# A change to a kernel

A Trainium2 kernel in raw Bass. Each change is traced through the code before it is run; then its result is given, and at the end why.

## The inputs

From the reference program:

~~~python
kernel_name = 'mk_conv_preact_d2_conv_nchw32_r4_3a4aba'
~~~

The reference program's inputs, by name, type and shape:

~~~text
x: float32 [8, 32, 128, 128]
L0_conv_weight: float32 [32, 32, 3, 3]
L0_conv_bias: float32 [32]
L1_conv_weight1: float32 [32, 32, 36]
L1_conv_weight2: float32 [32, 32, 36]
~~~

## The kernel

This version passes the check below. Parts that the changes do not touch are left out, as marked.

~~~python
from contextlib import ExitStack
import numpy as np
import concourse.bass as bass
from concourse import mybir
F32 = mybir.dt.float32
F16 = mybir.dt.float16
I32 = mybir.dt.int32
ALU = mybir.AluOpType
ACT = mybir.ActivationFunctionType
AX = mybir.AxisListType
ABSMAX = bass.bass_isa.ReduceOp.absmax
B, C, IMG = 8, 32, 128
P = 128
QUADS = 4
BLK = IMG // 2
COLS = BLK * BLK
PAD = BLK + 2
BANK = 512
ROWS = BANK // BLK
UNITS = 4
UBANKS = 2
UCOLS = UBANKS * BANK
UROWS = UBANKS * ROWS
SLOTS = 3
A_ROWS = [0, 2 * ROWS + 1, 4 * ROWS + 1, 6 * ROWS + 1, BLK]
H_ROWS = [0, ROWS + 1, 2 * ROWS + 1, 4 * ROWS + 1, 6 * ROWS + 1, BLK]
C1_BANKS = [0, 2, 4, 6, 7, 8]
C1_PARTS = len(C1_BANKS) - 1
H_PIECES = len(H_ROWS) - 1
ACT_STATS = 1
TAPS = 9
KEEP_H, KEEP_LAST_H, KEEP_Q, KEEP_A = 8, 24, 18, 22
KSIZE = 36
GN_MEMBERS = 2 * QUADS
IN_MEMBERS = QUADS
MAXV = 127.0
ROUND = 12582912.0
GN_EPS = 1e-5
IN_EPS = 1e-5
SLOPE = 0.2
WMAX_STEP = 17
ACT_SCALE = 256.0
W_SCALE = 1024.0
def disco_psi():
    h, w, cutoff, nr, nphi = 64, 64, 0.02, 6, 7
    r_max = int(np.floor(cutoff * (min(h, w) - 1)))
    iy, ix = np.meshgrid(np.arange(-r_max, r_max + 1), np.arange(-r_max, r_max + 1), indexing="ij")
    y, x = iy * (1.0 / (h - 1)), ix * (1.0 / (w - 1))
# ... lines 49 to 53 left out
    for j in range(1, nr):
        rad = np.maximum(0.0, 1.0 - np.abs(r - j * dr) / dr) * inside
        for k in range(nphi):
            d = np.abs(np.mod(phi - k * dphi + np.pi, 2.0 * np.pi) - np.pi)
            basis.append(rad * np.maximum(0.0, 1.0 - d / dphi))
    return np.stack(basis).astype(np.float32)
def shape_constants():
    p = np.arange(P)
    quad, ch = p // C, p % C
    same_group = (ch[:, None] // 2 == ch[None, :] // 2)
    same_channel = (ch[:, None] == ch[None, :])
    gn_mask = (np.arange(GN_MEMBERS)[None, :] == (quad + QUADS * (ch % 2))[:, None])
    in_mask = (np.arange(IN_MEMBERS)[None, :] == quad[:, None])
    plain, scaled = [1.0, 1.0, 1.0], [1.0, 1.0 / ACT_SCALE, 1.0 / ACT_SCALE ** 2]
    masks = np.concatenate([np.kron(gn_mask, plain), np.kron(gn_mask, scaled),
                            np.kron(in_mask, scaled), np.kron(in_mask, plain)], axis=1)
    return np.concatenate([same_group, same_channel, masks], axis=1).astype(np.float32)
def conv_block_kernel(nc, x_d, w0_d, bias_d, w12_d, const_d, out_d):
    psi = disco_psi()
    with ExitStack() as ctx:
        def sb(name, shape, dt):
            return ctx.enter_context(nc.sbuf_tensor(name, shape, dt))
        def sem(name):
            return ctx.enter_context(nc.semaphore(name))
        xs = sb("xs", [P, B * COLS], F32)
        hi = [sb(f"hi{p}", [P, PAD, PAD], F16) for p in range(2)]
        lo = [sb(f"lo{p}", [P, PAD, PAD], F16) for p in range(2)]
        wide = [sb(f"wide{p}", [P, COLS], F32) for p in range(2)]
        scaled = sb("scaled", [P, UCOLS], F32)
        kernels = scaled[0:C, :].bitcast(F16)
        k0 = kernels[:, 0:TAPS * C].rearrange("p (k o) -> p k o", o=C)
        k12 = kernels[:, TAPS * C:5 * TAPS * C].rearrange("p (v k o) -> p v k o", v=4, o=C)
        own0 = sb("own0", [P, 2, 2, C], F16)
        side0 = sb("side0", [P, 2, 2, C], F16)
        vert0 = sb("vert0", [P, 2, 2, C], F16)
        corn0 = sb("corn0", [P, 2, 2, C], F16)
        own12 = sb("own12", [P, 4, 2, 2, C], F16)
        side12 = sb("side12", [P, 4, 2, 2, C], F16)
        vert12 = sb("vert12", [P, 4, 2, 2, C], F16)
        const = sb("const", [P, 2 * P + 6 * (GN_MEMBERS + IN_MEMBERS)], F32)
        bias = sb("bias", [P, 1], F32)
# ... lines 95 to 112 left out
        STAGES = ("x", "x1", "c1", "c2")
        bn = {s: sb(f"bn_{s}", [P, UNITS * UBANKS, 6], F32) for s in STAGES[:-1]}
        bn["c2"] = sb("bn_c2_mixed", [P, 3 * ACT_STATS + 6 * UBANKS * (UNITS - ACT_STATS)], F32)
        c2_sum = sb("c2_sum", [P, ACT_STATS], F32)
        c2_square = sb("c2_square", [P, ACT_STATS], F32)
# ... lines 118 to 127 left out
        def staged(cols):
            nonlocal stage_at
            v = xs[:, stage_at:stage_at + cols]
            stage_at += cols
            return v
        w12 = staged(2 * KSIZE * C)[0:C].rearrange("p (v k o) -> p v k o", v=2, k=KSIZE)
        kern = staged(2 * TAPS * C)[0:C].rearrange("p (v k o) -> p v k o", v=2, k=TAPS)
        kern_s = staged(2 * TAPS * C)[0:C].rearrange("p (v k o) -> p v k o", v=2, k=TAPS)
        w0 = staged(TAPS * C)[0:C]
        w0_s = staged(TAPS * C)[0:C]
        ring = ctx.enter_context(nc.psum_tensor("ring", [P, SLOTS, UBANKS, BANK], F32))
        gathered_gn = ctx.enter_context(nc.psum_tensor("gathered_gn", [P, BANK], F32))
        gathered_in = ctx.enter_context(nc.psum_tensor("gathered_in", [P, BANK], F32))
        gather_ps = {s: (gathered_gn if s in ("x", "x1") else gathered_in)[:, at:at + 3 * members[s]]
                     for s, at in (("x", 0), ("x1", 0), ("c1", 0), ("c2", BANK // 2))}
        gather_w = {s: const[:, 0:P] if s in ("x", "x1") else const[:, P:2 * P] for s in STAGES}
        mask, at = {}, 2 * P
        for s in STAGES:
            mask[s] = const[:, at:at + 3 * members[s]].rearrange("p (j e) -> p j e", e=3)
            at += 3 * members[s]
        small_in = sem("small_in")
        x_in = [sem(f"x_in{par}") for par in range(2)]
        w_step = sem("w_step")
        wmax_done = sem("wmax_done")
        kernels_ready = sem("kernels_ready")
        weights_ready = sem("weights_ready")
        x_summed = sem("x_summed")
        neg_mean_done = sem("neg_mean_done")
        own_x_step = sem("own_x_step")
        gn_wide = [sem(f"gn_wide{par}") for par in range(2)]
        gn_max = sem("gn_max")
        amax_step = sem("amax_step")
        sx_done = sem("sx_done")
        q_step = sem("q_step")
        quant_known = sem("quant_known")
        stat_bn = {s: sem(f"stat_bn_{s}") for s in STAGES}
        stat_step = {s: sem(f"stat_step_{s}") for s in STAGES}
        spread_ready = {s: sem(f"spread_ready_{s}") for s in STAGES}
        gathered = {s: sem(f"gathered_{s}") for s in STAGES}
        moments_ready = {s: sem(f"moments_ready_{s}") for s in STAGES}
        pool_step = {s: sem(f"pool_step_{s}") for s in STAGES}
        centre_ready = sem("centre_ready")
        norm_ready = {s: sem(f"norm_ready_{s}") for s in STAGES}
        q_scaled = sem("q_scaled")
        q_ready = sem("q_ready")
        a_ready = sem("a_ready")
        h_norm = sem("h_norm")
        h_act = sem("h_act")
        h_ready = sem("h_ready")
        a_low = sem("a_low")
        h_low = sem("h_low")
        conv_done = [sem(f"conv{v}_done") for v in range(3)]
        x1_done = sem("x1_done")
        taken = [x1_done] + [sem(f"conv{v}_taken") for v in (1, 2)]
        c2_summed = sem("c2_summed")
        h2_norm = sem("h2_norm")
        h2_act = sem("h2_act")
        out_ready = sem("out_ready")
        stored = sem("stored")
        def hold(eng, semaphore, value):
            eng.wait_ge(semaphore, value)
            eng.nop(nofuse=True)
        def xs_cols(b, u, n=UCOLS):
            return xs[:, bass.ds(b * COLS + u * UCOLS, n)]
        def grid(ap):
            return ap.rearrange("p (r c) -> p r c", c=BLK)
        def inner(tile, u):
            return tile[:, 1 + u * UROWS:1 + (u + 1) * UROWS, 1:1 + BLK]
        def wide_u(par, u):
            return wide[par][:, u * UCOLS:(u + 1) * UCOLS]
        def rows_of(tile, r0, r1):
            return tile[:, 1 + r0:1 + r1, 1:1 + BLK]
        def wide_rows(par, r0, r1):
            return wide[par][:, r0 * BLK:r1 * BLK]
        def slot_ap(n):
            return ring[:, n % SLOTS, :, :].rearrange("p b c -> p (b c)")
        POOL_GN = [*range(2, B, 2), B - 3]
        def x_moments(par):
            return moments_x2 if par else moments["x"]
        FIRST = {1: 0, 0: 4, 2: 8}
        block = ctx.enter_context(nc.Block())
        @block.sync
        def _(sp):
            def load(b, par):
                sp.dma_start(xs_cols(b, 0, COLS), x_d[bass.ds(b, 1), :, :].rearrange("b p n -> (b p) n")
                             ).then_inc(x_in[par], 16)
            sp.dma_start(w12.rearrange("p v k o -> p (v k o)"), w12_d[:, :]).then_inc(small_in, 16)
            sp.dma_start(w0, w0_d[:, :]).then_inc(small_in, 16)
            sp.dma_start(bias[:], bias_d[:, :]).then_inc(small_in, 16)
            sp.dma_start(const[:], const_d[:, :]).then_inc(small_in, 16)
            load(0, 0)
            load(1, 1)
            with sp.Fori(0, B // 2 - 2) as i:
                for par in range(2):
                    sp.wait_ge(x_in[par], 16 * (i + 1))
                    load(2 * i + 2 + par, par)
            sp.wait_ge(kernels_ready, 1)
            for par in range(2):
                sp.wait_ge(x_in[par], 16 * (B // 2 - 1))
                load(B - 2 + par, par)
            with sp.Fori(0, B - 1) as b:
                for half in range(2):
                    sp.wait_ge(out_ready, UNITS * (b + 2) + 2 * half + 2)
                    sp.dma_start(out_d[bass.ds(b, 1), :, 2 * half * UCOLS:2 * (half + 1) * UCOLS]
                                 .rearrange("b p n -> (b p) n"),
                                 xs_cols(b, 2 * half, 2 * UCOLS)).then_inc(stored, 16)
            for u in range(UNITS):
                sp.wait_ge(out_ready, UNITS * (B + 1) + u + 1)
                sp.dma_start(out_d[B - 1, :, u * UCOLS:(u + 1) * UCOLS],
                             xs_cols(B - 1, u)).then_inc(stored, 16)
            sp.wait_ge(stored, 16 * (2 * (B - 1) + UNITS))
        @block.scalar
        def _(act):
            def assemble(kernel, own, side, vert, corn):
                k = kernel.rearrange("p (ty tx) o -> p tx ty o", ty=3)
                last = None
                for qx in range(2):
                    for qy in range(2):
                        q = slice(C * (2 * qx + qy), C * (2 * qx + qy + 1))
                        nc.scalar.copy(own[q, :, :, :], k[:, 1 - qx:3 - qx, 1 - qy:3 - qy, :])
                        dx = -1 if qx else 1
                        nc.scalar.copy(side[q, 1 - qx, :, :], k[:, 1 - dx, 1 - qy:3 - qy, :])
                        dy = -1 if qy else 1
                        last = nc.scalar.copy(vert[q, :, 1 - qy, :], k[:, 1 - qx:3 - qx, 1 - dy, :])
                        if corn is not None:
                            last = nc.scalar.copy(corn[q, 1 - qx, 1 - qy, :], k[:, 1 - dx, 1 - dy, :])
                return last
            def assemble12(v):
                return assemble(k12[:, v, :, :], own12[:, v], side12[:, v], vert12[:, v], None)
            act.wait_ge(kernels_ready, 1)
            assemble(k0, own0, side0, vert0, corn0)
            for v in range(2):
                assemble12(v)
            def gn_x(b, par):
                hold(act, norm_ready["x"], b + 1)
                hold(act, gn_max, b + 1)
                nc.scalar.activation(wide[par][:], xs_cols(b, 0, COLS), ACT.Identity,
                                     bias=gn_shift[:, bass.ds(b, 1)],
                                     scale=gn_scale[:, bass.ds(b, 1)]).then_inc(gn_wide[par], 1)
            def x_sums(b, n, par=0):
                junk = [tile[1][:, 1:1 + BLK, 1:1 + BLK] for tile in (hi, lo)]
                hold(act, x_in[par], 16 * (n + 1) if par == 0 else 16 * (B // 2))
                nc.scalar.activation(junk[0], grid(xs_cols(b, 0, COLS)), ACT.Identity, scale=-1.0 / COLS,
                                     accum_out=x_neg_mean[:, bass.ds(b, 1)]).then_inc(neg_mean_done, 1)
                hold(act, neg_mean_done, n)
                nc.scalar.activation(junk[1], grid(xs_cols(b, 0, COLS)), ACT.Square, bias=x_neg_mean[:, bass.ds(b, 1)],
                                     accum_out=x_square[:, bass.ds(b, 1)]).then_inc(x_summed, 1)
# ... lines 275 to 283 left out
            def quant_affine(b, par, u):
                if u or not isinstance(b, int) or b:
                    hold(act, q_ready, UNITS * b + u)
                nc.scalar.activation(scaled[:], xs_cols(b, u), ACT.Identity,
                                     bias=q_shift[:, bass.ds(b, 1)],
                                     scale=q_scale[:, bass.ds(b, 1)]).then_inc(q_scaled, 1)
            def take1(t, par, n):
                k0, k1 = C1_BANKS[n:n + 2]
                act.wait_ge(conv_done[1], C1_PARTS * t + n + 1)
                bank = k0 % UBANKS
                nc.scalar.copy(wide_rows(par, k0 * ROWS, k1 * ROWS),
                               ring[:, (FIRST[1] + k0 // UBANKS) % SLOTS, bank:bank + k1 - k0, :]
                               .rearrange("p b c -> p (b c)")).then_inc(taken[1], 1)
            def take2(t, par, u):
                act.wait_ge(conv_done[2], UNITS * t + u + 1)
                slot = slot_ap(FIRST[2] + u)
                if u >= ACT_STATS:
                    nc.scalar.copy(wide_u(par, u), slot).then_inc(taken[2], 1)
                    return
                nc.scalar.activation(wide_u(par, u), slot, ACT.Identity, accum_out=c2_sum[:, u:u + 1]
                                     ).then_inc(c2_summed, 1)
                hold(act, c2_summed, ACT_STATS * t + u + 1)
                nc.scalar.activation(slot, slot, ACT.Square, bias=c2_sum[:, u:u + 1], scale=-float(UCOLS),
                                     accum_out=c2_square[:, u:u + 1]).then_inc(taken[2], 1)
            def split_x1(b, par, n):
                r0, r1 = A_ROWS[n:n + 2]
                if n == 0:
                    hold(act, norm_ready["x1"], b + 1)
                hold(act, out_ready, UNITS * b + (r1 - 1) // UROWS + 1)
                x1 = xs[:, bass.ds(b * COLS + r0 * BLK, (r1 - r0) * BLK)]
                nc.scalar.activation(wide_rows(par, r0, r1), x1, ACT.Identity,
                                     bias=shift["x1"][:], scale=scale["x1"][:])
                nc.scalar.activation(rows_of(hi[par], r0, r1), grid(x1), ACT.Identity,
                                     bias=shift["x1"][:], scale=scale["x1"][:]).then_inc(a_ready, 1)
            def norm_h(t, par, n):
                if n == 0:
                    hold(act, norm_ready["c1"], t + 1)
                rows = wide_rows(par, *H_ROWS[n:n + 2])
                nc.scalar.activation(rows, rows, ACT.Identity,
                                     bias=shift["c1"][:], scale=scale["c1"][:]).then_inc(h_norm, 1)
            def high_h(t, par, n):
                r0, r1 = H_ROWS[n:n + 2]
                act.wait_ge(h_act, H_PIECES * t + n + 1)
                nc.scalar.copy(rows_of(hi[par], r0, r1), grid(wide_rows(par, r0, r1))).then_inc(h_ready, 1)
            def norm_h2(t, par, u):
                if u == 0:
                    hold(act, norm_ready["c2"], t + 1)
                nc.scalar.activation(wide_u(par, u), wide_u(par, u), ACT.Identity,
                                     bias=shift["c2"][:], scale=scale["c2"][:]).then_inc(h2_norm, 1)
            def period(t, par, before=True, now=True, after=True):
                other = 1 - par
                if before:
                    norm_h(t - 1, other, 4)
                    high_h(t - 1, other, 3)
                if after:
                    quant_affine(t + 1, other, 0)
                if before:
                    take2(t - 1, other, 0)
                    high_h(t - 1, other, 4)
                    take2(t - 1, other, 1)
                if now:
                    split_x1(t, par, 0)
                if before:
                    take2(t - 1, other, 2)
                if now:
                    split_x1(t, par, 1)
                if before:
                    take2(t - 1, other, 3)
                if now:
                    split_x1(t, par, 2)
                    split_x1(t, par, 3)
                if after:
                    quant_affine(t + 1, other, 1)
                if now:
                    take1(t, par, 0)
                if before:
                    norm_h2(t - 1, other, 0)
                if after:
                    quant_affine(t + 1, other, 2)
                if now:
                    take1(t, par, 1)
                if before:
                    norm_h2(t - 1, other, 1)
                if after:
                    quant_affine(t + 1, other, 3)
                if before:
                    norm_h2(t - 1, other, 2)
                if now:
                    for u in range(2, 5):
                        take1(t, par, u)
                    norm_h(t, par, 0)
                    norm_h(t, par, 1)
                    high_h(t, par, 0)
                    norm_h(t, par, 2)
                    high_h(t, par, 1)
                if before:
                    norm_h2(t - 1, other, 3)
                if now:
                    high_h(t, par, 2)
                    norm_h(t, par, 3)
            act.wait_ge(quant_known, 1)
            act.wait_ge(weights_ready, 1)
            period(-1, 1, before=False, now=False)
            period(0, 0, before=False)
            with act.Fori(0, B // 2 - 1) as i:
                period(2 * i + 1, 1)
                period(2 * i + 2, 0)
            period(B - 1, 1, after=False)
            period(B, 0, now=False, after=False)
        @block.gpsimd
        def _(pool):
            pool.wait_ge(w_step, WMAX_STEP)
            nc.gpsimd.partition_all_reduce(wmax_all[:], wmax[:], P, ABSMAX).then_inc(wmax_done, 1)
            def normalise(s, b, source, eps, mean_unit, scale_ap, shift_ap, offset=None):
                hold(pool, moments_ready[s], b + 1)
                nc.gpsimd.tensor_scalar(var_eps[s][:], source[:, 1:2], 1.0, eps, ALU.mult, ALU.add
# ... lines 400 to 423 left out
            def norm_x1(b):
                normalise("x1", b, moments["x1"], GN_EPS / ACT_SCALE ** 2, ACT_SCALE, scale["x1"][:], shift["x1"][:],
                          offset=bias[:])
            def norm_c(v, t):
                normalise(f"c{v}", t, moments[f"c{v}"], in_eps[:, v - 1:v], ACT_SCALE if v == 1 else 1.0,
                          scale[f"c{v}"][:], shift[f"c{v}"][:])
            def period(t, par, before=True, now=True, after=True):
                if before:
                    norm_c(1, t - 1)
                if now:
                    norm_x1(t)
                if before:
                    norm_c(2, t - 1)
# ... lines 437 to 444 left out
        def _(dve):
            steps = [0]
            def w_link(ins):
                steps[0] += 1
                ins.then_inc(w_step, 1)
                dve.wait_ge(w_step, steps[0])
            for p in range(2):
# ... lines 452 to 500 left out
            def bn_unit(s, b, u, src):
                for h in range(UBANKS):
                    ins = nc.vector.bn_stats(bn[s][:, u * UBANKS + h, :], src(h))
                if u == UNITS - 1:
                    ins.then_inc(stat_bn[s], 1)
            def spread_stats(s, b):
                hold(dve, stat_bn[s], b + 1)
                ins = nc.vector.bn_aggr(own_stat[s][:, 1:3], bn[s][:])
                ins.then_inc(stat_step[s], 1)
                if s == "x1":
                    dve.wait_ge(stat_step[s], 2 * b + 1)
# ... lines 512 to 519 left out
            def group_moments(s, b):
                hold(dve, gathered[s], b + 1)
                nc.vector.bn_aggr(moments[s][:], gather_ps[s]).then_inc(moments_ready[s], 1)
            def x_stats(b, par, i):
                hold(dve, x_in[par], 16 * (i + 1))
                for u in range(UNITS):
                    bn_unit("x", b, u, lambda h: xs[:, bass.ds(b * COLS + u * UCOLS + h * BANK, BANK)])
            def x_spread(b, bn_count):
                hold(dve, stat_bn["x"], bn_count)
                x_members(b, nc.vector.bn_aggr(own_stat["x"][:, 1:3], bn["x"][:]))
            def x_spread_sums(b, n):
                hold(dve, x_summed, n)
                nc.vector.tensor_scalar(own_stat["x"][:, 1:2], x_neg_mean[:, bass.ds(b, 1)], -1.0, None, ALU.mult)
                x_members(b, nc.vector.tensor_scalar(own_stat["x"][:, 2:3], x_square[:, bass.ds(b, 1)], 1.0 / COLS,
                                                     None, ALU.mult))
            def x_members(b, last):
                last.then_inc(own_x_step, 1)
                dve.wait_ge(own_x_step, b + 1)
                nc.vector.tensor_tensor(spread["x"][:], mask["x"],
                                        own_stat["x"][:].unsqueeze(1).to_broadcast([P, GN_MEMBERS, 3]),
                                        ALU.mult).then_inc(spread_ready["x"], 1)
            def x_group(b, par, first=False):
                hold(dve, gathered["x"], b + 1)
                if not first:
                    hold(dve, norm_ready["x"], b - 1)
                nc.vector.bn_aggr(x_moments(par)[:], gather_ps["x"]).then_inc(moments_ready["x"], 1)
            def x_max(b, par, n):
                dve.wait_ge(gn_wide[par], n)
                nc.vector.tensor_reduce(amax[:, bass.ds(b, 1)], wide[par][:], AX.X, ALU.max,
                                        apply_absolute_value=True).then_inc(gn_max, 1)
            nc.vector.memset(amax[:], 0.0).then_inc(gn_max, 1)
            dve.wait_ge(gn_max, 1)
            nc.vector.memset(amax1[:], 0.0).then_inc(gn_max, 1)
            for b in range(2):
                x_stats(b, b, 0)
                x_spread(b, b + 1)
                x_group(b, b, first=True)
            with dve.Fori(0, B // 2 - 2) as i:
                x_stats(2 * i + 3, 1, i + 1)
# ... lines 559 to 577 left out
            dve.wait_ge(q_step, 1)
            nc.vector.tensor_scalar(dequant[:], dequant[:], 1.0 / (MAXV * MAXV), None, ALU.mult)
            nc.vector.tensor_scalar(qmul[:], sx_inv[:], MAXV, None, ALU.mult).then_inc(q_step, 1)
            dve.wait_ge(q_step, 2)
            nc.vector.tensor_scalar(q_scale[:], gn_scale[:], qmul[:], None, ALU.mult).then_inc(out_ready, 2 * UNITS)
            nc.vector.tensor_scalar(q_shift[:], gn_shift[:], qmul[:], None, ALU.mult).then_inc(quant_known, 1)
            def quantise(b, par, u):
                if u == 0 and (not isinstance(b, int) or b >= 2):
                    dve.wait_ge(conv_done[2], UNITS * (b - 1))
                dve.wait_ge(q_scaled, UNITS * b + u + 1)
                nc.vector.tensor_scalar(inner(hi[par], u), grid(scaled[:]), ROUND, -ROUND,
                                        ALU.add, ALU.add).then_inc(q_ready, 1)
            def x1_unit(b, u):
                dve.wait_ge(conv_done[0], UNITS * b + u + 1)
                nc.vector.scalar_tensor_tensor(xs_cols(b, u), slot_ap(FIRST[0] + u), dequant[:], xs_cols(b, u),
                                               ALU.mult, ALU.add).then_inc(x1_done, 1)
            def x1_stats(b, u):
                hold(dve, x1_done, UNITS * b + u + 1)
                bn_unit("x1", b, u, lambda h: xs[:, bass.ds(b * COLS + u * UCOLS + h * BANK, BANK)])
            def low_part(ready, low, rows, b, par, n):
                r0, r1 = rows[n:n + 2]
                dve.wait_ge(ready, (len(rows) - 1) * b + n + 1)
                nc.vector.tensor_tensor(rows_of(lo[par], r0, r1), grid(wide_rows(par, r0, r1)),
                                        rows_of(hi[par], r0, r1), ALU.subtract).then_inc(low, 1)
            def conv1_stats(t, par, n):
                hold(dve, taken[1], C1_PARTS * t + n + 1)
                for k in range(*C1_BANKS[n:n + 2]):
                    ins = nc.vector.bn_stats(bn["c1"][:, k, :], wide_rows(par, k * ROWS, (k + 1) * ROWS))
                if n == C1_PARTS - 1:
                    ins.then_inc(stat_bn["c1"], 1)
            def conv2_stats(t, par, u):
                hold(dve, taken[2], UNITS * t + u + 1)
                if u < ACT_STATS:
                    nc.vector.tensor_scalar(bn["c2"][:, 3 * u + 1:3 * u + 2], c2_sum[:, u:u + 1], 1.0 / UCOLS, None,
                                            ALU.mult)
                    nc.vector.tensor_scalar(bn["c2"][:, 3 * u + 2:3 * u + 3], c2_square[:, u:u + 1],
                                            1.0 / UCOLS ** 2, None, ALU.mult)
                    return
                for k in range(u * UBANKS, (u + 1) * UBANKS):
                    at = 3 * ACT_STATS + 6 * (k - ACT_STATS * UBANKS)
                    ins = nc.vector.bn_stats(bn["c2"][:, at:at + 6], wide_rows(par, k * ROWS, (k + 1) * ROWS))
                if u == UNITS - 1:
                    ins.then_inc(stat_bn["c2"], 1)
            def leaky(src, done):
                nc.vector.scalar_tensor_tensor(src, src, SLOPE, src, ALU.mult, ALU.max).then_inc(done, 1)
            def leaky_h(t, par, n):
                dve.wait_ge(h_norm, H_PIECES * t + n + 1)
                leaky(wide_rows(par, *H_ROWS[n:n + 2]), h_act)
            def leaky_out(t, par, u):
                dve.wait_ge(h2_norm, UNITS * t + u + 1)
                leaky(wide_u(par, u), h2_act)
            def output(t, par, u):
                dve.wait_ge(h2_act, UNITS * t + u + 1)
                nc.vector.scalar_tensor_tensor(xs_cols(t, u), wide_u(par, u), bias[:], xs_cols(t, u),
                                               ALU.add, ALU.add).then_inc(out_ready, 1)
            def period(t, par, before=True, now=True, after=True):
                other = 1 - par
                if after:
# ... lines 636 to 638 left out
                if now:
                    low_part(a_ready, a_low, A_ROWS, t, par, 2)
                if before:
                    group_moments("c2", t - 1)
                if now:
                    low_part(a_ready, a_low, A_ROWS, t, par, 3)
                if after:
                    quantise(t + 1, other, 1)
# ... lines 647 to 677 left out
                if now:
                    low_part(h_ready, h_low, H_ROWS, t, par, 0)
                    leaky_h(t, par, 2)
                    low_part(h_ready, h_low, H_ROWS, t, par, 1)
                if after:
                    x1_stats(t + 1, 1)
                if now:
                    low_part(h_ready, h_low, H_ROWS, t, par, 2)
                    leaky_h(t, par, 3)
                if after:
                    x1_unit(t + 1, 3)
                    x1_stats(t + 1, 2)
                if now:
                    low_part(h_ready, h_low, H_ROWS, t, par, 3)
                if after:
                    x1_stats(t + 1, 3)
                if now:
                    conv2_stats(t, par, 0)
                if after:
                    spread_stats("x1", t + 1)
                if now:
                    leaky_h(t, par, 4)
                if after:
                    group_moments("x1", t + 1)
                if before:
                    leaky_out(t - 1, other, 2)
                if now:
                    low_part(h_ready, h_low, H_ROWS, t, par, 4)
                if before:
                    leaky_out(t - 1, other, 3)
                    output(t - 1, other, 2)
                if after:
                    low_part(a_ready, a_low, A_ROWS, t + 1, other, 0)
                if now:
                    conv2_stats(t, par, 1)
                if before:
                    output(t - 1, other, 3)
                if now:
                    conv2_stats(t, par, 2)
                if after:
                    low_part(a_ready, a_low, A_ROWS, t + 1, other, 1)
                if now:
                    conv2_stats(t, par, 3)
            period(-1, 1, before=False, now=False)
            period(0, 0, before=False)
            with dve.Fori(0, B // 2 - 1) as i:
                period(2 * i + 1, 1)
                period(2 * i + 2, 0)
            period(B - 1, 1, after=False)
            period(B, 0, now=False, after=False)
        @block.tensor
        def _(pe):
            def gather(s, b):
                pe.wait_ge(spread_ready[s], b + 1)
                nc.tensor.matmul(gather_ps[s], gather_w[s], spread[s][:].rearrange("p j e -> p (j e)"),
                                 start=True, stop=True).then_inc(gathered[s], 1)
            def keep_clock(v, b, n):
                wait_slot(v, b, 0)
                for _ in range(n):
                    nc.tensor.matmul(ring[:, FIRST[v] % SLOTS, 0, :], own12[:, 0].rearrange("p x y o -> p (x y o)"),
                                     own12[:].rearrange("p v x y o -> p (v x y o)"), start=True, stop=True)
            def conv_bank(dst, k, parts, corners):
                r = k * ROWS
                def window(tile, dy, dx):
                    return tile[:, 1 + dy + r:1 + dy + r + ROWS, 1 + dx:1 + dx + BLK]
                def out(a, n):
                    return dst[a:a + n, :].rearrange("p (r c) -> p r c", c=BLK)
                own_parts = [(tile, own) for tile, own, _, _ in parts]
                for n, (tile, own) in enumerate(own_parts if corners is not None else own_parts[:-1]):
                    nc.tensor.matmul(out(0, P), own.rearrange("p x y o -> p (x y o)"), window(tile, 0, 0),
                                     start=(n == 0), stop=False)
                for tile, _, side, _ in parts:
                    for px in range(2):
                        nc.tensor.matmul(out(64 * px, 64), side[:, px].rearrange("p y o -> p (y o)"),
                                         window(tile, 0, 1 if px else -1), start=False, stop=False)
                last_tile = parts[-1][0]
                for tile, _, _, vert in parts:
                    for px in range(2):
                        for py in range(2):
                            nc.tensor.matmul(out(C * (2 * px + py), C), vert[:, px, py, :],
                                             window(tile, 1 if py else -1, 0), start=False, stop=False)
                if corners is not None:
                    for px in range(2):
                        for py in range(2):
                            ins = nc.tensor.matmul(out(C * (2 * px + py), C), corners[:, px, py, :],
                                                   window(last_tile, 1 if py else -1, 1 if px else -1),
                                                   start=False, stop=True)
                else:
                    tile, own = own_parts[-1]
                    ins = nc.tensor.matmul(out(0, P), own.rearrange("p x y o -> p (x y o)"), window(tile, 0, 0),
                                           start=False, stop=True)
                return ins
            def wait_slot(v, b, u):
                t = b - 1 if v == 0 else b
                n = FIRST[v] + u - SLOTS
                if n < 0:
                    if not isinstance(t, int) or t >= 1:
                        pe.wait_ge(taken[2], UNITS * (t - 1) + UNITS + n + 1)
                elif n < FIRST[0]:
                    if not isinstance(t, int) or t >= 0:
                        pe.wait_ge(taken[1], C1_PARTS * t + C1_BANKS.index((n + 1) * UBANKS))
                elif n < FIRST[2]:
                    if isinstance(t, int) and t == B - 1:
                        pe.wait_ge(taken[1], C1_PARTS * (t + 1))
                    else:
                        pe.wait_ge(taken[0], UNITS * (t + 1) + n - FIRST[0] + 1)
                else:
                    pe.wait_ge(taken[2], UNITS * t + n - FIRST[2] + 1)
            def conv_half(v, b, par, u, h):
                if h == 0:
                    wait_slot(v, b, u)
                dst = ring[:, (FIRST[v] + u) % SLOTS, h, :]
                k = u * UBANKS + h
                if v == 0:
                    pe.wait_ge(q_ready, UNITS * b + min(u + 1 + h, UNITS))
                    ins = conv_bank(dst, k, [(hi[par], own0[:], side0[:], vert0[:])], corn0[:])
                else:
                    low, rows = (a_low, A_ROWS) if v == 1 else (h_low, H_ROWS)
                    below = min((k + 1) * ROWS, BLK - 1)
                    pe.wait_ge(low, (len(rows) - 1) * b + next(n for n in range(1, len(rows)) if rows[n] > below))
                    c = v - 1
                    ins = conv_bank(dst, k, [(hi[par], own12[:, c], side12[:, c], vert12[:, c]),
                                             (hi[par], own12[:, 2 + c], side12[:, 2 + c], vert12[:, 2 + c]),
                                             (lo[par], own12[:, c], side12[:, c], vert12[:, c])], None)
                if (k + 1 in C1_BANKS) if v == 1 else h == UBANKS - 1:
                    ins.then_inc(conv_done[v], 1)
            def period(t, par, before=True, now=True, after=True):
                other = 1 - par
                if now:
                    for k in range(0, 3):
                        conv_half(1, t, par, *divmod(k, UBANKS))
                if before:
                    gather("c2", t - 1)
                if now:
                    for k in range(3, 8):
                        conv_half(1, t, par, *divmod(k, UBANKS))
                if after:
                    for k in range(0, 3):
                        conv_half(0, t + 1, other, *divmod(k, UBANKS))
                if now:
                    gather("c1", t)
                if after:
                    for k in range(3, 8):
                        conv_half(0, t + 1, other, *divmod(k, UBANKS))
                if now:
                    keep_clock(2, t, KEEP_H if after else KEEP_LAST_H)
                    for k in range(0, 5):
                        conv_half(2, t, par, *divmod(k, UBANKS))
                if after:
                    gather("x1", t + 1)
                if now:
                    for k in range(5, 8):
                        conv_half(2, t, par, *divmod(k, UBANKS))
            with pe.Fori(0, B) as b:
                gather("x", b)
            pe.wait_ge(weights_ready, 1)
            pe.wait_ge(amax_step, 1)
            keep_clock(0, 0, KEEP_Q)
            period(-1, 1, before=False, now=False)
            pe.wait_ge(taken[0], UNITS)
            keep_clock(1, 0, KEEP_A)
            period(0, 0, before=False)
            with pe.Fori(0, B // 2 - 1) as i:
                period(2 * i + 1, 1)
                period(2 * i + 2, 0)
            period(B - 1, 1, after=False)
            period(B, 0, now=False, after=False)
def to_blocks(a):
    b = a.shape[0]
    return a.reshape(b, C, BLK, 2, BLK, 2).transpose(0, 5, 3, 1, 2, 4).reshape(b, P, COLS)
def from_blocks(a):
    b = a.shape[0]
    return a.reshape(b, 2, 2, C, BLK, BLK).transpose(0, 3, 4, 2, 5, 1).reshape(b, C, IMG, IMG)
def kernel(x, L0_conv_weight, L0_conv_bias, L1_conv_weight1, L1_conv_weight2):
    import concourse.bacc as bacc
    from concourse.bass_utils import run_bass_kernel_spmd
    def four(a):
        return np.ascontiguousarray(np.tile(a.reshape(C, -1), (QUADS, 1)))
    w0 = np.asarray(L0_conv_weight).transpose(1, 2, 3, 0)[:, ::-1, ::-1, :]
    w12 = np.stack([np.asarray(L1_conv_weight1), np.asarray(L1_conv_weight2)]).transpose(2, 0, 3, 1)
    arrays = {
        "x_dram": np.ascontiguousarray(to_blocks(np.asarray(x))),
        "w0_dram": np.ascontiguousarray(w0.reshape(C, -1)),
        "bias_dram": four(np.asarray(L0_conv_bias)),
        "w12_dram": np.ascontiguousarray(w12.reshape(C, -1)),
        "const_dram": shape_constants(),
    }
    nc = bacc.Bacc("TRN2", target_bir_lowering=False, num_devices=1)
    ins = [nc.dram_tensor(n, a.shape, mybir.dt.from_np(a.dtype), kind="ExternalInput").ap()
           for n, a in arrays.items()]
    out = nc.dram_tensor("out_dram", (B, P, COLS), F32, kind="ExternalOutput").ap()
    conv_block_kernel(nc, *ins, out)
    r = run_bass_kernel_spmd(nc, [arrays], core_ids=[0])
    return from_blocks(r.results[0]["out_dram"])
~~~

## The check

Each version is built for the chip and then run in the instruction-level simulator with its race detector on. The run must end, and the outputs must be finite and agree with the reference within bounds. A version can fail by a data race, a semaphore race, a deadlock, NaN or inf, wrong values, a read of memory that it has not written, or a refusal by the build. The simulator fills memory that was never written with NaN and refuses most reads of bytes that still belong to an earlier tile.

## Change 1, to the kernel above

~~~diff
--- before.py
+++ after.py
@@ -736,36 +736,48 @@
                 for _ in range(n):
                     nc.tensor.matmul(ring[:, FIRST[v] % SLOTS, 0, :], own12[:, 0].rearrange("p x y o -> p (x y o)"),
                                      own12[:].rearrange("p v x y o -> p (v x y o)"), start=True, stop=True)
-            def conv_bank(dst, k, parts, corners):
+            def window(tile, k, dy, dx, q0=0, n=P):
                 r = k * ROWS
-                def window(tile, dy, dx):
-                    return tile[:, 1 + dy + r:1 + dy + r + ROWS, 1 + dx:1 + dx + BLK]
-                def out(a, n):
-                    return dst[a:a + n, :].rearrange("p (r c) -> p r c", c=BLK)
-                own_parts = [(tile, own) for tile, own, _, _ in parts]
-                for n, (tile, own) in enumerate(own_parts if corners is not None else own_parts[:-1]):
-                    nc.tensor.matmul(out(0, P), own.rearrange("p x y o -> p (x y o)"), window(tile, 0, 0),
-                                     start=(n == 0), stop=False)
-                for tile, _, side, _ in parts:
-                    for px in range(2):
-                        nc.tensor.matmul(out(64 * px, 64), side[:, px].rearrange("p y o -> p (y o)"),
-                                         window(tile, 0, 1 if px else -1), start=False, stop=False)
-                last_tile = parts[-1][0]
-                for tile, _, _, vert in parts:
+                return tile[q0:q0 + n, 1 + dy + r:1 + dy + r + ROWS, 1 + dx:1 + dx + BLK]
+            def bank_out(u, v, h, a, n):
+                return ring[a:a + n, (FIRST[v] + u) % SLOTS, h, :].rearrange("p (r c) -> p r c", c=BLK)
+            def own_banks(v, u, parts, start, stop):
+                for h in range(UBANKS):
+                    for n, (tile, own) in enumerate(parts):
+                        ins = nc.tensor.matmul(bank_out(u, v, h, 0, P), own.rearrange("p x y o -> p (x y o)"),
+                                               window(tile, u * UBANKS + h, 0, 0), start=start and n == 0,
+                                               stop=stop and n == len(parts) - 1)
+                return ins
+            def cross_rows(v, u, c, par, hs, start, stop):
+                hv = 1 - hs
+                terms = [(hi[par], c), (hi[par], 2 + c), (lo[par], c)]
+                for n, (tile, w) in enumerate(terms):
+                    first, last = start and n == 0, stop and n == len(terms) - 1
                     for px in range(2):
                         for py in range(2):
-                            nc.tensor.matmul(out(C * (2 * px + py), C), vert[:, px, py, :],
-                                             window(tile, 1 if py else -1, 0), start=False, stop=False)
-                if corners is not None:
+                            q0 = 64 * (1 - px)
+                            nc.tensor.matmul(bank_out(u, v, hs, C * (2 * px + py), C),
+                                             side12[q0:q0 + 64, w, px, py, :],
+                                             window(tile, u * UBANKS + hs, 0, 1 if px else -1, q0, 64),
+                                             start=first, stop=last)
                     for px in range(2):
                         for py in range(2):
-                            ins = nc.tensor.matmul(out(C * (2 * px + py), C), corners[:, px, py, :],
-                                                   window(last_tile, 1 if py else -1, 1 if px else -1),
-                                                   start=False, stop=True)
-                else:
-                    tile, own = own_parts[-1]
-                    ins = nc.tensor.matmul(out(0, P), own.rearrange("p x y o -> p (x y o)"), window(tile, 0, 0),
-                                           start=False, stop=True)
+                            q0 = 64 * px
+                            ins = nc.tensor.matmul(bank_out(u, v, hv, C * (2 * px + py), C),
+                                                   vert12[q0:q0 + 64, w, px, py, :],
+                                                   window(tile, u * UBANKS + hv, 1 if py else -1, 0, q0, 64),
+                                                   start=first, stop=last)
+                return ins
+            def cross_columns(u, par):
+                for h in range(UBANKS):
+                    k = u * UBANKS + h
+                    for part in range(3):
+                        for px in range(2):
+                            for py in range(2):
+                                dx, dy = (1 if px else -1), (1 if py else -1)
+                                w, dy, dx = ((side0, 0, dx), (vert0, dy, 0), (corn0, dy, dx))[part]
+                                ins = nc.tensor.matmul(bank_out(u, 0, h, C * (2 * px + py), C), w[:, px, py, :],
+                                                       window(hi[par], k, dy, dx), start=False, stop=part == 2)
                 return ins
             def wait_slot(v, b, u):
                 t = b - 1 if v == 0 else b
@@ -783,51 +795,48 @@
                         pe.wait_ge(taken[0], UNITS * (t + 1) + n - FIRST[0] + 1)
                 else:
                     pe.wait_ge(taken[2], UNITS * t + n - FIRST[2] + 1)
-            def conv_half(v, b, par, u, h):
-                if h == 0:
-                    wait_slot(v, b, u)
-                dst = ring[:, (FIRST[v] + u) % SLOTS, h, :]
-                k = u * UBANKS + h
+            def conv_unit(v, b, par, u):
+                wait_slot(v, b, u)
                 if v == 0:
-                    pe.wait_ge(q_ready, UNITS * b + min(u + 1 + h, UNITS))
-                    ins = conv_bank(dst, k, [(hi[par], own0[:], side0[:], vert0[:])], corn0[:])
-                else:
-                    low, rows = (a_low, A_ROWS) if v == 1 else (h_low, H_ROWS)
-                    below = min((k + 1) * ROWS, BLK - 1)
-                    pe.wait_ge(low, (len(rows) - 1) * b + next(n for n in range(1, len(rows)) if rows[n] > below))
-                    c = v - 1
-                    ins = conv_bank(dst, k, [(hi[par], own12[:, c], side12[:, c], vert12[:, c]),
-                                             (hi[par], own12[:, 2 + c], side12[:, 2 + c], vert12[:, 2 + c]),
-                                             (lo[par], own12[:, c], side12[:, c], vert12[:, c])], None)
-                if (k + 1 in C1_BANKS) if v == 1 else h == UBANKS - 1:
-                    ins.then_inc(conv_done[v], 1)
+                    pe.wait_ge(q_ready, UNITS * b + min(u + 2, UNITS))
+                    own_banks(0, u, [(hi[par], own0[:])], True, False)
+                    cross_columns(u, par).then_inc(conv_done[0], 1)
+                    return
+                low, rows = (a_low, A_ROWS) if v == 1 else (h_low, H_ROWS)
+                below = min((u + 1) * UROWS, BLK - 1)
+                pe.wait_ge(low, (len(rows) - 1) * b + next(n for n in range(1, len(rows)) if rows[n] > below))
+                pe.nop(nofuse=True)
+                c = v - 1
+                cross_rows(v, u, c, par, 0, True, False)
+                own_banks(v, u, [(hi[par], own12[:, c]), (hi[par], own12[:, 2 + c]), (lo[par], own12[:, c])],
+                          False, False)
+                parts_done = sum(u * UBANKS < k <= (u + 1) * UBANKS for k in C1_BANKS) if v == 1 else 1
+                cross_rows(v, u, c, par, 1, False, True).then_inc(conv_done[v], parts_done)
             def period(t, par, before=True, now=True, after=True):
                 other = 1 - par
                 if now:
-                    for k in range(0, 3):
-                        conv_half(1, t, par, *divmod(k, UBANKS))
+                    conv_unit(1, t, par, 0)
                 if before:
                     gather("c2", t - 1)
                 if now:
-                    for k in range(3, 8):
-                        conv_half(1, t, par, *divmod(k, UBANKS))
-                if after:
-                    for k in range(0, 3):
-                        conv_half(0, t + 1, other, *divmod(k, UBANKS))
+                    for u in range(1, UNITS):
+                        conv_unit(1, t, par, u)
+                if after:
+                    conv_unit(0, t + 1, other, 0)
                 if now:
                     gather("c1", t)
                 if after:
-                    for k in range(3, 8):
-                        conv_half(0, t + 1, other, *divmod(k, UBANKS))
+                    for u in range(1, UNITS):
+                        conv_unit(0, t + 1, other, u)
                 if now:
                     keep_clock(2, t, KEEP_H if after else KEEP_LAST_H)
-                    for k in range(0, 5):
-                        conv_half(2, t, par, *divmod(k, UBANKS))
+                    for u in range(0, 2):
+                        conv_unit(2, t, par, u)
                 if after:
                     gather("x1", t + 1)
                 if now:
-                    for k in range(5, 8):
-                        conv_half(2, t, par, *divmod(k, UBANKS))
+                    for u in range(2, UNITS):
+                        conv_unit(2, t, par, u)
             with pe.Fori(0, B) as b:
                 gather("x", b)
             pe.wait_ge(weights_ready, 1)
~~~

### Trace

1. The diff by hunk.
- `conv_bank` is removed. `window` gains `k`, `q0`, `n`; `bank_out` names a `ring` bank; `own_banks`, `cross_rows` and `cross_columns` are new.
- `conv_half` becomes `conv_unit`: two banks at once, one wait set, `pe.nop(nofuse=True)` for v=1,2, and `conv_done[1]` raised by `parts_done`.
- `period` on PE moves from banks `range(0,3)`, `range(3,8)`, `range(0,5)`, `range(5,8)` to whole units around the three gathers.

2. Is every term still added? For v=1,2, `cross_rows(...,0,True,False)` puts side terms in bank 0 and vertical terms in bank 1. `own_banks` adds three centre terms to each. `cross_rows(...,1,False,True)` puts side in bank 1 and vertical in bank 0. The terms list is (hi,c), (hi,2+c), (lo,c) each time, as the removed code had. For v=0 the centre comes first, then side0, vert0, corn0 per bank, each output quadrant by itself. All terms are present.

3. Does halving the contraction drop side data? `assemble` writes `side[q, 1 - qx, :, :]`, so the weights for output px are filled only on inputs with qx = 1-px, partitions 64(1-px) to 64(1-px)+63. The new `q0 = 64 * (1 - px)` is exactly that half. The other half, which the old full contraction also used, is not written by `assemble`; it had to be zero for the old result.

4. Does it drop vertical data? `vert[q, :, 1 - qy, :] = k[:, 1 - qx:3 - qx, 1 - dy, :]` fills inputs of both qx. The new `q0 = 64 * px` keeps only qx = px. What is left out has tx = 1-qx+px with qx≠px: qx=0, px=1 gives tx=2; qx=1, px=0 gives tx=0. The row tap is ty = 1-dy, 0 or 2. So each omitted weight is a corner tap of the 3x3 kernel.

5. Are those corner taps zero for conv1 and conv2? `cutoff=0.02` and spacing 1/63: an axis tap has radius 0.0159, a corner 0.0224. `rad` is multiplied by `inside`, whose definition is among the left-out lines. The passing code gives independent evidence: `assemble12` passes `None` for `corn` and omits diagonal block shifts, where only corner taps land. With nonzero corners that convolution would lack terms. The numbers point the same way, so dropping them costs nothing. v=0 has true corners, and `cross_columns` keeps full K=128.

6. Start flags. With n=0 in the first `cross_rows`, `start=first` is True on four matmuls of M=32, at output partitions 0, 32, 64, 96 of bank 0, then on four of bank 1. The Trainium skill's PSUM page says a first matmul clears bits over the bank and only the 32-partition quadrants it writes. Each quadrant of each bank is started once, covering all 512 columns. n=1,2, the centres (`False, False`) and the second `cross_rows` then accumulate. In v=0 the full-height centre matmul starts the whole bank once. No partial sum is overwritten.

7. Row tiles sharing a bank: can K=64 matmuls collide? The PSUM page warns that two TensorE writes from different row tiles of one tiling mode into one bank × quadrant raise an error. In bank hs, px=0 uses rows 64-127 into quadrants 0,1 and px=1 uses rows 0-63 into quadrants 2,3. In bank hv, px=0 uses rows 0-63 into quadrants 0,1 and px=1 rows 64-127 into 2,3. Within one `cross_rows` each bank × quadrant sees one row tile through all three n. The second call swaps them: bank 0 quadrant 0 goes from row tile 64 to row tile 0, but six K=128, M=128 centre matmuls that occupy every row group stand between. The quoted vendor guide states the ban per bank, while the page's measured rule is bank × quadrant; a whole-bank check would object to px=0 beside px=1. That remains a residual risk.

8. Across units: u and u+1 use slots (FIRST+u)%3 and the next, so end-of-unit row tiles meet no bank of the next unit's start. Conv1 u=3 is slot 0, conv0 u=0 slot 1, conv0 u=3 slot 1, keep_clock slot 2. The keep_clock matmuls are full height.

9. Operand legality. Stationary `side12[q0:q0+64, w, px, py, :]` is [64, 32] fp16, moving is [64, 8, 64] from the same start partition 0 or 64, output 32 partitions by 512 fp32 in one bank. The tensor engine page allows row positions 0/32/64/96 matching operand starts. Window upper row: k=7, dy=1 gives 58 to 66, equal to PAD=66. `(side0, 0, dx)` is evaluated before `dy, dx` are rebound, so the tuple is right.

10. `conv_done[1]` counts. C1_BANKS above 0: 2, 4, 6, 7, 8. u=0: 1; u=1: 1; u=2: 1; u=3: 2. Five per sample, equal to C1_PARTS. `take1` n=3 waits for 5t+4 and is released at 5t+5; n=4 likewise. One in-order engine raises it. The last matmul carries the increment, and matmuls complete in program order by the tensor page, row tiles included, so both banks are complete. v=0,2 raise 1 per unit, as before.

11. Waits on inputs. A_ROWS [0,17,33,49,64]: u=0 below 16 gives n=1; u=1 below 32, n=2; u=2 below 48, n=3; u=3 below 63, n=4. H_ROWS [0,9,17,33,49,64]: 2, 3, 4, 5. q_ready: 4b+2, +3, +4, +4. Each equals the old odd-bank wait, so the unit's lower halo is covered, and `take1`/`take2` overwrite `wide` only after the matching low_part, as formerly. `wait_slot` is called per unit, formerly at h==0.

12. Could the new order deadlock? Before gather c2 PE now needs only conv1 u=0, formerly bank 2 too. Before gather c1 it needs conv0 u=0, formerly bank 2 too. Before gather x1 it needs conv2 u=0,1 with h_low 3, formerly bank 4 with h_low 4. No gather needs more. Even banks wait longer within a unit, yet no unit was signalled before its odd bank, except bank 6 of conv1; that one waited a_low n=4, which bank 7 waits for as well, and bank 7 needed no `taken` from bank 6. First trip (t=-1), middle and the last two (t=7, after=False; t=8, now=False) use the same guards.

13. WAR on `hi`: `quantise` waits conv_done[2] 4(b-1), `high_h` follows c1 statistics of all conv1 banks, both still after whole-unit increments. The added nop only holds PE's queue after the waits. Left-out lines of memsets and DVE `period` decide nothing new here, since no new bytes are read.

14. Weighing: the riskiest new access is the pair of 64-row tiles into one bank; it closes on `q0 = 64 * (1 - px)` against `q0 = 64 * px` with `hv = 1 - hs`, which keeps each bank × quadrant on one row tile between full-height matmuls. The dropped vertical half rests on zero corner taps. Counts and orders hold. The forecast is a pass, with a bank conflict as the likeliest alternative.

Verdict before the run: it passes the check (chance of passing: 80 in 100).

### Result

The version failed with a data race.

~~~text
PsumBankConflict: PSUM bank conflict (core 0): PE WRITE(ring) and the earlier PE WRITE(ring) both use PSUM bank 1, partitions 0-31, and nothing orders them: the earlier instruction is PE instruction #174 and engine PE is only synchronized with PE instructions through #131. PSUM collision: two Tensor Engine matmuls from different row tiles (stationary operands at SBUF partitions 0 and 64, tiling mode 64x32) write the same PSUM bank quadrant (partitions 0-31 and 0-31) without ordering. The PE array runs different row tiles of one tiling mode concurrently; on trn2 this is NRT error 1004 (PSUM_COLLISION) at 4 or more fp32 columns per matmul and silently wrong sums at 1-2 columns.
Prior Instruction I-2292 :  PE Matmult out=[dt.float32@ring_set+512:[[3072, 32], [1, 512]]] in=[dt.float16@lo0_set+529:[[4356, 64], [66, 8], [1, 64]], dt.float16@vert12_set:[[512, 64], [1, 32]]] start_tensor_calc=False stop_tensor_calc=False tile_size=(64, 32) tile_position=(0, 0) 
Current Instruction I-2302 :  PE Matmult out=[dt.float32@ring_set+512:[[3072, 32], [1, 512]]] in=[dt.float16@hi0_set+279378:[[4356, 64], [66, 8], [1, 64]], dt.float16@side12_set+32768:[[512, 64], [1, 32]]] start_tensor_calc=False stop_tensor_calc=False tile_size=(64, 32) tile_position=(64, 0) 
~~~

## Trying a fix

Both writes are in ring bank 1, partitions 0-31. The earlier, I-2292 (PE #174), is `vert12` with `lo0` at row tile 0: first `cross_rows`, `hv` = 1, px=0, n=2. I-2302 is `side12` at partition 64 (32768 = 64 * 512): second `cross_rows`, `hs` = 1, px=0, n=0. Four vertical matmuls from I-2292 and six centres lie between. Step 7 saw this swap for bank 0 and trusted the centres; queue order through them is no wait, and PE is synchronized only through #131. The second `cross_rows` call set it off, for both banks, every unit, v=1 and v=2. A repair must make PE await completion before the swap. Waiting on the last centre covers all these places and keeps both half-height contractions; full-height side matmuls would give one of them up.

~~~diff
--- before.py
+++ after.py
@@ -181,4 +181,5 @@
         taken = [x1_done] + [sem(f"conv{v}_taken") for v in (1, 2)]
         c2_summed = sem("c2_summed")
+        centre_done = {v: sem(f"conv{v}_centre_done") for v in (1, 2)}
         h2_norm = sem("h2_norm")
         h2_act = sem("h2_act")
@@ -810,5 +811,6 @@
                 cross_rows(v, u, c, par, 0, True, False)
                 own_banks(v, u, [(hi[par], own12[:, c]), (hi[par], own12[:, 2 + c]), (lo[par], own12[:, c])],
-                          False, False)
+                          False, False).then_inc(centre_done[v], 1)
+                hold(pe, centre_done[v], UNITS * b + u + 1)
                 parts_done = sum(u * UBANKS < k <= (u + 1) * UBANKS for k in C1_BANKS) if v == 1 else 1
                 cross_rows(v, u, c, par, 1, False, True).then_inc(conv_done[v], parts_done)
~~~

The last centre raises `centre_done[v]` once per unit, so `UNITS * b + u + 1` is exact in unrolled and looped periods, and matmuls complete in order, so the wait covers the first `cross_rows`. Only earlier PE work feeds it, so no deadlock arises. Slot reuse is already ordered through `taken`. Remaining risks are two more semaphores, register pressure in the loop, and wrong values if the dropped corner taps are not zero. These weigh less than the closed fault. Chance of passing: 85 in 100.

The patched version passed the check.

The run confirms that completion order at the swap clears the message; the patched version was not run on a chip. It cures the fault with more order than needed: waiting for the first `cross_rows` should suffice, and waiting for the centres gives up queueing the second call behind them. "Four vertical matmuls from I-2292" counts I-2292 itself; three lie between. "Must" is too strong, since the cause names full-height side matmuls as another way.

## Why change 1 failed

The rule is in the message and, in the Trainium skill, on the PSUM page: different row tiles of one tiling mode may not write one bank quadrant unordered, and software must synchronize them. Before the change, `conv_bank` used all 128 input partitions for every matmul, so no row tile ever changed. Harm on a chip is unclear: six full-height 512-column matmuls probably keep the pair apart, but no run measured that.

The trace in hindsight. Step 7 failed. It found the swap, then closed it with "six K=128, M=128 centre matmuls that occupy every row group stand between", taking work in the array for synchronization. The printed code has no wait on a PE semaphore between the two `cross_rows` calls; the unit's waits and its `pe.nop(nofuse=True)` come before the first.

The risk that step 7 kept open was the wrong one: px=0 beside px=1 in different quadrants of one bank. The message objects to one quadrant, and the patched version passes with that px arrangement unchanged.

Step 14 repeated the error with "between full-height matmuls". The message bears out the geometry in step 9, and the counts in step 10 and the row thresholds in step 11 hold.

To carry over. When matmuls are cut to fewer than 128 rows, list the row tile of every write to each PSUM bank quadrant. Where it changes from one write to a later one of the same tiling mode, look between the two for an explicit drain or for a wait that rests on the completion of the earlier matmul, directly or through another engine, and do not count full-height matmuls as that order.
